# A change to a kernel

A Trainium2 kernel in Tile for eight cores. Each change is traced through the code before it is run; then its result is given, and at the end why.

## The inputs

From the reference program:

~~~python
kernel_name = 'mk_recurrent_d1_jaxref_r8_50cd53'
~~~

The reference program's inputs, by name, type and shape, before any split over the cores:

~~~text
L0_attn_hidden_states: bfloat16 [8, 512, 128]
L0_attn_Wq: bfloat16 [256, 128]
L0_attn_bq: bfloat16 [256]
L0_attn_Wk: bfloat16 [256, 128]
L0_attn_bk: bfloat16 [256]
L0_attn_Wv: bfloat16 [256, 128]
L0_attn_bv: bfloat16 [256]
L0_attn_Wo: bfloat16 [128, 256]
L0_attn_bo: bfloat16 [128]
L0_ffn_wq: bfloat16 [128, 128]
L0_ffn_wk: bfloat16 [128, 128]
L0_ffn_wv: bfloat16 [128, 128]
L0_ffn_wp: bfloat16 [128, 128]
L0_ffn_wo: bfloat16 [128, 128]
L0_ffn_ln1_g: bfloat16 [128]
L0_ffn_ln1_b: bfloat16 [128]
L0_ffn_ln2_g: bfloat16 [128]
L0_ffn_ln2_b: bfloat16 [128]
L0_ffn_sel_w: bfloat16 [128, 32]
L0_ffn_keys: bfloat16 [32, 128, 128]
L0_ffn_values: bfloat16 [32, 128, 128]
~~~

## The kernel

This version passes the check below.

~~~python
import numpy as np
import concourse.bass as bass
import concourse.tile as tile
from concourse import mybir
F32 = mybir.dt.float32
F16 = mybir.dt.float16
BF16 = mybir.dt.bfloat16
ALU = mybir.AluOpType
AF = mybir.ActivationFunctionType
AX = mybir.AxisListType
S, D, H, E = 512, 128, 16, 32
NF = 59
NKEEP = 54
R_Q = 2 * NF
R_M = R_Q + 8
NPE = 12
SHIFT = 70.0
R_OK = 1e33
def input_shard_spec():
    return {"L0_attn_hidden_states": (("core_a", "core_b", "hbm"), None, None)}
def _tables():
    f = 1.0 / 10000.0 ** (np.arange(0, D, 2, dtype=np.float64) / D)
    low = f[NKEEP:]
    n = NF - NKEEP
    lo2, hi2 = low[-1] ** 2, low[0] ** 2
    th = np.cos((2 * np.arange(n) + 1) * np.pi / (2 * n))
    nodes2 = (lo2 + hi2) / 2 + (hi2 - lo2) / 2 * th
    nodes = np.sqrt(nodes2)
    L = np.ones((n, len(low)))
    for a in range(n):
        for c in range(n):
            if c != a:
                L[a] *= (low**2 - nodes2[c]) / (nodes2[a] - nodes2[c])
    fr = np.concatenate([f[:NKEEP], nodes])
    csin = np.zeros((NF, 64))
    ccos = np.zeros((NF, 64))
    csin[:NKEEP, :NKEEP] = ccos[:NKEEP, :NKEEP] = np.eye(NKEEP)
    ccos[NKEEP:, NKEEP:] = L
    csin[NKEEP:, NKEEP:] = L * low[None, :] / nodes[:, None]
    mg = np.zeros((128, 2, 128))
    mg[:64, 0, :NF] = csin.T
    mg[64:, 0, NF:R_Q] = ccos.T
    mg[64:, 1, :NF] = ccos.T
    mg[:64, 1, NF:R_Q] = -csin.T
    ident_q = np.zeros((128, 2, 128))
    for g in range(4):
        for d in range(8):
            ident_q[32 * g + d, 0, R_Q + d] = 1.0
    tok = (4 * np.arange(128)[None, :] + np.arange(4)[:, None]).reshape(-1)
    ang = fr[:, None] * tok[None, :]
    phi = np.zeros((128, S))
    phi[:NF], phi[NF:R_Q] = np.sin(ang), np.cos(ang)
    phi[R_M] = 1.0
    rc = np.zeros((128, S))
    rs = np.zeros((128, S))
    rc[:NF] = rc[NF:R_Q] = np.cos(ang)
    rs[:NF] = rs[NF:R_Q] = np.sin(ang)
    rc[R_Q : R_Q + 8] = 1.0
    rot = np.concatenate([np.stack([rc[:, 256 * h : 256 * h + 256], rs[:, 256 * h : 256 * h + 256]], 1) for h in (0, 1)], 1)
    return mg, ident_q, phi, rot
def kernel(tc, ins, outs):
    nc = tc.nc
    out = outs[0]
    mg, ident_q, phi, rot_np = _tables()
    mgf = mg.reshape(128, 256)
    mg_hi = mgf.astype(np.float16)
    mg_lo = (mgf - mg_hi.astype(np.float64)).astype(np.float16)
    c_16 = nc.inline_tensor(
        np.concatenate([np.eye(128), mg_hi, mg_lo, ident_q.reshape(128, 256)], axis=1).astype(np.float16), name="c_16"
    )
    c_id32 = nc.inline_tensor(np.eye(128).astype(np.float32), name="c_id32")
    c_rot = nc.inline_tensor(rot_np.astype(np.float32).reshape(128, 1024), name="c_rot")
    sel = np.zeros((E, NPE, 128), np.float16)
    sel[np.arange(NPE), np.arange(NPE)] = 1.0
    c_sel = nc.inline_tensor(sel.reshape(E, NPE * 128), name="c_sel")
    c_phi = nc.inline_tensor(phi.astype(np.float16), name="c_phi")
    A = lambda n: ins["L0_attn_" + n]
    W = lambda n: ins["L0_ffn_" + n]
    v, s, g, t = nc.vector, nc.scalar, nc.gpsimd, nc.tensor
    sc8 = float(1.0 / np.sqrt(8.0))
    sc128 = float(1.0 / np.sqrt(128.0))
    with (
        tc.sbuf_pool(name="const", bufs=1) as cp,
        tc.sbuf_pool(name="work", bufs=3) as wk,
        tc.sbuf_pool(name="pbuf", bufs=4) as pb,
        tc.sbuf_pool(name="fallback", bufs=1) as fb,
        tc.psum_pool(name="ps_a", bufs=2) as psa,
        tc.psum_pool(name="ps_st", bufs=2) as pst,
        tc.psum_pool(name="ps_m", bufs=1) as psm,
        tc.psum_pool(name="ps_s", bufs=1) as pss,
        tc.manual_schedule(engines={mybir.EngineType.PE, mybir.EngineType.DVE, mybir.EngineType.Activation, mybir.EngineType.Pool}),
    ):
        s.preload_act_table_set("natural_log_exp_and_others")
        x = cp.tile([128, 4, 128], BF16, name="x")
        nc.sync.dma_start(out=x[:], in_=A("hidden_states").rearrange("o (p f) d -> p (o f) d", f=4))
        wraw = {n: cp.tile([128, 128], BF16, name="raw_" + n) for n in ("wq", "wk", "wp", "wv", "wo")}
        s.dma_start(out=wraw["wp"][:], in_=W("wp")[:, :])
        c16 = cp.tile([128, 896], F16, name="c16")
        s.dma_start(out=c16[:], in_=c_16[:, :])
        id16 = c16[:, 0:128]
        for n in ("wk", "wq"):
            s.dma_start(out=wraw[n][:], in_=W(n)[:, :])
        vecs = cp.tile([128, 4], BF16, name="vecs")
        ld = nc.sync.dma_start
        for k, n in enumerate(("ln1_g", "ln1_b")):
            ld(out=vecs[:, k : k + 1], in_=W(n).rearrange("(p o) -> p o", o=1))
        id32t = cp.tile([128, 128], F32, name="id32")
        id32 = id32t[:]
        ld(out=id32, in_=c_id32[:, :])
        kst = [cp.tile([128, 4, S], F16, name=f"kst{q}") for q in range(4)]
        aw = cp.tile([128, 3, 2, 128], BF16, name="aw")
        for k, n in enumerate(("Wq", "Wk")):
            ld(out=aw[:, k], in_=A(n).rearrange("(h p) d -> p h d", h=2))
        abq = cp.tile([128, 2, 2], BF16, name="abq")
        ld(out=abq[:, 0, :], in_=A("bq").rearrange("(h p) -> p h", h=2))
        ld(out=kst[0][:], in_=c_phi[:, :].unsqueeze(1).to_broadcast([128, 4, S]))
        rot = cp.tile([128, 2, 2, 256], F32, name="rot")
        rv = c_rot[:, :].rearrange("p (h a b) -> p h a b", h=2, a=2)
        ld(out=rot[:, 0], in_=rv[:, 0])
        ld(out=wraw["wv"][:], in_=W("wv")[:, :])
        ld(out=aw[:, 2], in_=A("Wv").rearrange("(h p) d -> p h d", h=2))
        awo = cp.tile([128, 2, 128], BF16, name="awo")
        ld(out=awo[:], in_=A("Wo").rearrange("d (h e) -> d h e", h=2))
        ld(out=abq[:, 1, :], in_=A("bv").rearrange("(h p) -> p h", h=2))
        abo = cp.tile([1, 128], BF16, name="abo")
        ld(out=abo[:], in_=A("bo").rearrange("(o d) -> o d", o=1))
        epst = cp.tile([128, 2], F32, name="epst")
        v.memset(epst[:, 0:1], 1e-5)
        v.memset(epst[:, 1:2], 1e-10)
        mhalf = cp.tile([128, 2], F32, name="mhalf")
        g.memset(mhalf[:], -0.5)
        wpsp = cp.tile([128, 4, 4, 32], BF16, name="wpsp")
        v.memset(wpsp[:], 0.0)
        wsp = cp.tile([128, 4, 4, 32], F16, name="wsp")
        g.memset(wsp[:], 0.0)
        ones = cp.tile([1, 128], BF16, name="ones")
        g.memset(ones[:], 1.0)
        vaug = cp.tile([128, 4, H, 9], F16, name="vaug")
        g.memset(vaug[:], 1.0)
        w16 = cp.tile([128, 3, 128], F16, name="w16")
        idb = cp.tile([128, 128], BF16, name="idb")
        vecf = cp.tile([128, 4], F32, name="vecf")
        g.tensor_copy(wpsp[:, :, :, 0:8], wraw["wp"][:].rearrange("p (t g d) -> p t g d", t=4, g=4))
        g.tensor_copy(w16[:, 0, :], wraw["wk"][:])
        g.tensor_copy(wsp[:, :, :, 0:8], wraw["wq"][:].rearrange("p (t g d) -> p t g d", t=4, g=4))
        g.tensor_copy(idb[:], id16)
        dummy = cp.tile([128, 512], BF16, name="dummy")
        v.memset(dummy[:], 0.0)
        idle_ps = pst.tile([128, 512], F32, name="idle_ps", tag="st")
        def warm(k):
            for _ in range(k):
                t.matmul(idle_ps[:], dummy[:, 0:128], dummy[:], start=True, stop=True)
        warm(9)
        st6 = wk.tile([128, 4, 6], F32, name="st6")
        mv = cp.tile([128, 4, 2], F32, name="mv")
        for b in range(4):
            v.bn_stats(st6[:, b, :], x[:, b, :])
        for b in range(4):
            v.bn_aggr(mv[:, b, :], st6[:, b, :])
        r12 = cp.tile([128, 2, 4], F32, name="r12")
        for k in (1, 0):
            s.activation(r12[:, k, :], mv[:, :, 1], AF.Ln, bias=epst[:, k : k + 1], scale=(1.0, 1.0 + 1e-5)[k])
            s.activation(r12[:, k, :], r12[:, k, :], AF.Exp, scale=-0.5)
        wg = cp.tile([128, 4, 256], F16, name="wg")
        wgm = cp.tile([128, 4, 4, 256], F16, name="wgm")
        v.memset(wgm[:, 0:2], 0.0)
        g.memset(wgm[:, 2:4], 0.0)
        def build_wg(q, copy):
            ps = pss.tile([128, 256], F32, name="wg_ps", tag="s")
            w = wpsp[:, q].rearrange("p g d -> p (g d)")
            t.matmul(ps[:], id16, c16[:, 640:896], start=True, stop=False)
            t.matmul(ps[:], w, c16[:, 128:384], start=False, stop=False)
            t.matmul(ps[:], w, c16[:, 384:640], start=False, stop=True)
            copy(wg[:, q], ps[:])
            for j in range(4):
                rows = slice(32 * j, 32 * j + 8)
                v.tensor_copy(wgm[rows, q, j, :], wg[rows, q, :])
        z = cp.tile([128, 4, 128], F32, name="z")
        xn16 = cp.tile([128, 4, 128], F16, name="xn16")
        nmr = cp.tile([128, 4], F32, name="nmr")
        v.tensor_copy(vecf[:, 0:2], vecs[:, 0:2])
        x1h = cp.tile([128, S], F16, name="x1h")
        x1f = cp.tile([128, S], F32, name="x1f")
        x1l = cp.tile([128, S], F16, name="x1l")
        halves = (slice(0, 256), slice(256, 512))
        zts = [psm.tile([128, 256], F32, name="zt_a", tag="m"), psa.tile([128, 256], F32, name="zt_b", tag="a")]
        v.scalar_tensor_tensor(nmr[:], mv[:, :, 0], -1.0, r12[:, 0, :], op0=ALU.mult, op1=ALU.mult)
        for b in range(4):
            v.tensor_scalar(z[:, b, :], x[:, b, :], mv[:, b, 0:1], r12[:, 1, b : b + 1], op0=ALU.subtract, op1=ALU.mult)
            t.transpose(zts[b // 2][:, 128 * (b % 2) : 128 * (b % 2) + 128], z[:, b, :], id32)
        for c, zt in zip(halves, zts):
            s.activation(x1h[:, c], zt[:], AF.Identity, scale=vecf[:, 0:1], bias=vecf[:, 1:2])
        for c, zt in zip(halves, zts):
            v.tensor_scalar(x1f[:, c], zt[:], vecf[:, 0:1], vecf[:, 1:2], op0=ALU.mult, op1=ALU.add)
        for c in halves:
            v.tensor_sub(x1l[:, c], x1f[:, c], x1h[:, c])
        build_wg(0, s.copy)
        warm(3)
        def xn16_block(b):
            s.activation(xn16[:, b, :], x[:, b, :], AF.Identity, scale=r12[:, 0, b : b + 1], bias=nmr[:, b : b + 1])
        kt = cp.tile([128, S], F16, name="kt")
        qt = [cp.tile([128, S], F16, name=f"qt{q}") for q in range(4)]
        selw = cp.tile([128, E], BF16, name="selw")
        sel16 = cp.tile([128, E], F16, name="sel16")
        ktd = nc.dram_tensor("ktd", [128, S], F16, kind="Internal")
        def k_rows(q):
            if q == 0:
                for j in range(4):
                    ld(out=kst[q][R_Q : R_Q + 8, j, :], in_=kt[8 * j : 8 * j + 8, :])
                ld(out=ktd[:, :], in_=kt[:])
            else:
                ld(out=kst[q][R_Q : R_Q + 8, :, :], in_=ktd[32 * q : 32 * q + 32, :].rearrange("(j d) c -> d j c", d=8))
        def q_proj(q, c, eng, pool=pst, tag="st"):
            ps = pool.tile([128, c.stop - c.start], F32, name="q_ps", tag=tag)
            w = wsp[:, q].rearrange("p g d -> p (g d)")
            t.matmul(ps[:], w, x1h[:, c], start=True, stop=False)
            t.matmul(ps[:], w, x1l[:, c], start=False, stop=True)
            if eng is s:
                s.activation(qt[q][:, c], ps[:], AF.Copy)
            else:
                v.tensor_copy(qt[q][:, c], ps[:])
        q_proj(0, halves[0], v, psm, "m")
        kt_ps = pst.tile([128, S], F32, name="kt_ps", tag="st")
        t.matmul(kt_ps[:], w16[:, 0, :], x1h[:], start=True, stop=False)
        t.matmul(kt_ps[:], w16[:, 0, :], x1l[:], start=False, stop=True)
        for b in range(4):
            xn16_block(b)
        s.activation(kt[:], kt_ps[:], AF.Copy)
        ld(out=kst[1][:], in_=c_phi[:, :].unsqueeze(1).to_broadcast([128, 4, S]))
        k_rows(0)
        for q in (2, 3):
            ld(out=kst[q][:], in_=c_phi[:, :].unsqueeze(1).to_broadcast([128, 4, S]))
        k_rows(1)
        def late_loads():
            for q in (2, 3):
                k_rows(q)
            ld(out=rot[:, 1], in_=rv[:, 1])
            for k, n in enumerate(("ln2_g", "ln2_b")):
                ld(out=vecs[:, 2 + k : 3 + k], in_=W(n).rearrange("(p o) -> p o", o=1))
            ld(out=selw[:], in_=W("sel_w")[:, :])
            ld(out=wraw["wo"][:], in_=W("wo")[:, :])
        acc = cp.tile([128, 4, H, 8], F16, name="acc")
        pvs = cp.tile([128, 2, 4, 2, 4, 9], F32, name="pvs")
        U = [cp.tile([128, 2, 4, 256], F16, name=f"U{q}") for q in range(4)]
        xn = cp.tile([128, 4, 128], F32, name="xn")
        unit = lambda n: (n // 16, n % 16 // 4, n % 4)
        PT, NEGM, SS = {}, {}, {}
        small = None
        def build_u(n):
            hf, q, j0 = unit(n)
            cols = slice(256 * hf, 256 * hf + 256)
            gps = [psa.tile([128, 2, 256], F32, name="g_ps", tag="a") for _ in range(2)]
            for k in range(2):
                for a in range(2):
                    t.matmul(
                        gps[k][:, a, :], wgm[:, q, j0 + k, 128 * a : 128 * (a + 1)], qt[q][:, cols], start=True, stop=True,
                    )
            for k in range(2):
                cs = wk.tile([128, 2, 256], F32, name="cs")
                v.tensor_mul(cs[:], gps[k][:], rot[:, hf])
                g.tensor_add(U[q][:, hf, j0 + k, :], cs[:, 0, :], cs[:, 1, :])
        def sample(n):
            hf, q, _ = unit(n)
            SS[n // 4] = ps = psa.tile([128, 8, 64], F32, name="ss_ps", tag="a")
            NEGM[n // 4] = wk.tile([128, 8], F32, name="negm")
            for k in range(8):
                j, b = k // 2, k % 2
                t.matmul(
                    ps[:, k, :], U[q][0:R_M, hf, j, 128 * b : 128 * (b + 1)], kst[q][0:R_M, j, 0:128:2],
                    start=True, stop=True,
                )
            v.tensor_reduce(NEGM[n // 4][:], ps[:], axis=AX.X, op=ALU.max, negate=True)
        def max_row(n):
            hf, q, _ = unit(n)
            ps = SS[n // 4][0:8, 0:2, :].rearrange("p a b -> p (a b)")
            t.transpose(ps, NEGM[n // 4][:], id32)
            mt = wk.tile([8, 128], F16, name="mt")
            v.tensor_scalar(mt[:], ps, -SHIFT / sc8, None, op0=ALU.add)
            ld(out=U[q][R_M : R_M + 1, hf].rearrange("o h (b p) -> o (h b) p", b=2), in_=mt[:])
        def scores(n):
            hf, q, j = unit(n)
            ps = pst.tile([128, 4, 256], F32, name="st_ps", tag="st")
            if 22 <= n < 31:
                t.matmul(ps[:, 0, :], dummy[:, 0:128], dummy[:, 0:256], start=True, stop=True)
            for jb in range(4):
                t.matmul(
                    ps[:, jb, :], kst[q][0 : R_M + 1, j, 128 * jb : 128 * (jb + 1)], U[q][0 : R_M + 1, hf, j, :],
                    start=True, stop=True,
                )
            PT[n] = pb.tile([128, 4, 256], BF16, name="pt")
            s.activation(PT[n][:], ps[:], AF.Exp, scale=sc8)
        def pv_of(n):
            k = 72 * (n // 4 % 2)
            return small[:, k : k + 72].rearrange("p (b h d) -> p b h d", b=2, h=4)
        def values(n):
            hf, q, j = unit(n)
            pv = pv_of(n)
            for b in range(2):
                for jb in range(4):
                    t.matmul(
                        pv[:, b, j, :], PT[n][:, jb, 128 * b : 128 * (b + 1)], vaug[:, jb, 4 * q + j, :],
                        start=jb == 0, stop=jb == 3,
                    )
        def normalize(n):
            hf, q, _ = unit(n)
            v.tensor_copy(pvs[:, hf, q].rearrange("p b h d -> p (b h d)"), pv_of(n).rearrange("p b h d -> p (b h d)"))
            rc_ = wk.tile([128, 2, 4], F32, name="rc")
            v.reciprocal(rc_[:], pvs[:, hf, q, :, :, 8])
            g.tensor_mul(
                acc[:, 2 * hf : 2 * hf + 2, 4 * q : 4 * q + 4, :], pvs[:, hf, q, :, :, 0:8],
                rc_[:].unsqueeze(3).to_broadcast([128, 2, 4, 8]),
            )
        flags = [cp.tile([1, 1], mybir.dt.int32, name=f"fl{hf}") for hf in range(2)]
        def unsafe(hf, pool, tag):
            mx = wk.tile([128, 1], F32, name="mx")
            v.tensor_reduce(mx[:], pvs[:, hf, :, :, :, 8].rearrange("p q b h -> p (q b) h"), axis=AX.XY, op=ALU.max)
            mc_ = wk.tile([128, 1], F32, name="mc_")
            v.tensor_scalar(mc_[:], mx[:], R_OK, None, op0=ALU.is_ge)
            yield
            ps = pool.tile([1, 128], F32, name="mx_ps", tag=tag)
            t.transpose(ps[:], mc_[:], id32)
            v.tensor_reduce(flags[hf][:], ps[:], axis=AX.X, op=ALU.max)
        def exact_if(hf):
            flag = nc.values_load(flags[hf][0:1, 0:1], min_val=0, max_val=1, skip_runtime_bounds_check_because="is_ge gives 0 or 1")
            with tc.If(flag > 0):
                for q in range(4):
                    with tc.For_i(0, 4, 1) as j:
                        uh = fb.tile([128, 256], F16, name="uh")
                        kh = fb.tile([128, S], F16, name="kh")
                        vh = fb.tile([128, 4, 9], F16, name="vh")
                        v.tensor_copy(uh[0:R_M], U[q][0:R_M, hf, bass.ds(j, 1), :].rearrange("p o i -> p (o i)"))
                        v.tensor_copy(kh[:], kst[q][:, bass.ds(j, 1), :].rearrange("p o i -> p (o i)"))
                        v.tensor_copy(vh[:], vaug[:, :, bass.ds(4 * q + j, 1), :].rearrange("p b o d -> p b (o d)"))
                        negm = fb.tile([128, 2], F32, name="negx")
                        for b in range(2):
                            ps = psa.tile([128, S], F32, name="sx_ps", tag="a")
                            t.matmul(ps[:], uh[0:R_M, 128 * b : 128 * (b + 1)], kh[0:R_M, :], start=True, stop=True)
                            v.tensor_reduce(negm[:, b : b + 1], ps[:], axis=AX.X, op=ALU.max, negate=True)
                        ps = psa.tile([2, 128], F32, name="mx2_ps", tag="a")
                        t.transpose(ps[:], negm[:], id32)
                        mt = fb.tile([2, 128], F16, name="mtx")
                        v.tensor_copy(mt[:], ps[:])
                        nc.sync.dma_start(out=uh[R_M : R_M + 1, :].rearrange("o (b p) -> o b p", b=2), in_=mt[:])
                        pt = fb.tile([128, 4, 256], BF16, name="ptx")
                        for c in range(2):
                            ps = psa.tile([128, 2, 256], F32, name="stx_ps", tag="a")
                            for k in range(2):
                                jb = 2 * c + k
                                t.matmul(ps[:, k, :], kh[0 : R_M + 1, 128 * jb : 128 * (jb + 1)], uh[0 : R_M + 1, :], start=True, stop=True)
                            s.activation(pt[:, 2 * c : 2 * c + 2, :], ps[:], AF.Exp, scale=sc8)
                        pv = psa.tile([128, 2, 9], F32, name="pvx", tag="a")
                        for b in range(2):
                            for jb in range(4):
                                t.matmul(pv[:, b, :], pt[:, jb, 128 * b : 128 * (b + 1)], vh[:, jb, :], start=jb == 0, stop=jb == 3)
                        rc_ = fb.tile([128, 2, 1], F32, name="rcx")
                        v.reciprocal(rc_[:], pv[:, :, 8:9])
                        ah = fb.tile([128, 2, 8], F16, name="ah")
                        v.tensor_mul(ah[:], pv[:, :, 0:8], rc_[:].to_broadcast([128, 2, 8]))
                        v.tensor_copy(acc[:, 2 * hf : 2 * hf + 2, bass.ds(4 * q + j, 1), :].rearrange("p b o d -> p b (o d)"), ah[:])
                for _ in project(hf, psa, "a", fb):
                    pass
        sout = cp.tile([128, 4, 128], F32, name="sout")
        def complex_attention():
            xt_ps = psm.tile([128, S], F16, name="xt_ps", tag="m")
            for b in range(4):
                t.transpose(xt_ps[:, 128 * b : 128 * (b + 1)], xn16[:, b, :], id16)
            xnt = cp.tile([128, S], F16, name="xnt")
            s.activation(xnt[:], xt_ps[:], AF.Copy)
            yield
            ps = psm.tile([128, 132], F32, name="mc_ps", tag="m")
            for h in range(2):
                t.matmul(ps[:, 0:128], aw[:, 0, h, :], aw[:, 1, h, :], start=h == 0, stop=h == 1)
            for h in range(2):
                t.matmul(ps[:, 128:129], aw[:, 1, h, :], abq[:, 0, h : h + 1], start=h == 0, stop=h == 1)
            mc = cp.tile([128, 128], F16, name="mc")
            s.activation(mc[:], ps[:, 0:128], AF.Copy)
            cb = cp.tile([128, 1], F32, name="cb")
            s.activation(cb[:], ps[:, 128:129], AF.Copy)
            yield
            ps = psm.tile([128, S], F32, name="tt_ps", tag="m")
            t.matmul(ps[:], mc[:], xnt[:], start=True, stop=True)
            tt = cp.tile([128, S], F16, name="tt")
            s.activation(tt[:], ps[:], AF.Identity, bias=cb[:, 0:1])
            yield
            nm = cp.tile([128, 4], F32, name="nm")
            csum = cp.tile([128, 4], F32, name="csum")
            pc = cp.tile([128, 4, S], BF16, name="pc")
            for b in range(4):
                ps = psm.tile([128, S], F32, name="sc_ps", tag="m")
                t.matmul(ps[:], tt[:, 128 * b : 128 * (b + 1)], xnt[:], start=True, stop=True)
                nmc = wk.tile([128, 1], F32, name="nmc")
                v.tensor_reduce(nmc[:], ps[:], axis=AX.X, op=ALU.max, negate=True)
                v.tensor_scalar(nm[:, b : b + 1], nmc[:], sc128, None, op0=ALU.mult)
                s.activation(pc[:, b, :], ps[:], AF.Exp, scale=sc128, bias=nm[:, b : b + 1], accum_out=csum[:, b : b + 1])
                yield
            ps = psm.tile([128, 2, 128], BF16, name="wot_ps", tag="m")
            for h in range(2):
                t.transpose(ps[:, h, :], awo[:, h, :], idb[:])
            wot = cp.tile([128, 2, 128], BF16, name="wot")
            s.activation(wot[:], ps[:], AF.Copy)
            yield
            ps = psm.tile([128, 2, 128], F32, name="nc_ps", tag="m")
            for h in range(2):
                t.matmul(ps[:, 0, :], aw[:, 2, h, :], wot[:, h, :], start=h == 0, stop=h == 1)
            for h in range(2):
                t.matmul(ps[0:1, 1, :], abq[:, 1, h : h + 1], wot[:, h, :], start=h == 0, stop=False)
            t.matmul(ps[0:1, 1, :], ones[0:1, 0:1], abo[:], start=False, stop=True)
            ncw = cp.tile([128, 128], F16, name="ncw")
            s.activation(ncw[:], ps[:, 0, :], AF.Copy)
            bor = cp.tile([1, 4, 128], BF16, name="bor")
            s.activation(bor[:], ps[0:1, 1, :].unsqueeze(1).to_broadcast([1, 4, 128]), AF.Copy)
            yield
            ps = psm.tile([128, 4, 128], F32, name="vo_ps", tag="m")
            t.matmul(ps[:].rearrange("p b d -> p (b d)"), ones[:], bor[:].rearrange("p b d -> p (b d)"), start=True, stop=False)
            for b in range(4):
                t.matmul(ps[:, b, :], xnt[:, 128 * b : 128 * (b + 1)], ncw[:], start=False, stop=b == 3)
            vo = cp.tile([128, 4, 128], F16, name="vo")
            s.activation(vo[:], ps[:], AF.Copy)
            yield
            pct = cp.tile([128, 4, S], BF16, name="pct")
            for jj in range(2):
                ps = psm.tile([128, 2, S], BF16, name="pct_ps", tag="m")
                for k in range(2):
                    for b in range(4):
                        jb = 2 * jj + k
                        t.transpose(ps[:, k, 128 * b : 128 * (b + 1)], pc[:, b, 128 * jb : 128 * (jb + 1)], idb[:])
                (s.copy if jj else v.tensor_copy)(pct[:, 2 * jj : 2 * jj + 2, :], ps[:])
                yield
            ps = psm.tile([128, 4, 128], F32, name="so_ps", tag="m")
            for b in range(4):
                for jb in range(4):
                    t.matmul(ps[:, b, :], pct[:, jb, 128 * b : 128 * (b + 1)], vo[:, jb, :], start=jb == 0, stop=jb == 3)
                if b == 1:
                    yield
            yield
            rs_ = cp.tile([128, 4], F32, name="rs_")
            v.reciprocal(rs_[:], csum[:])
            v.tensor_mul(sout[:], ps[:], rs_[:].unsqueeze(2).to_broadcast([128, 4, 128]))
        src = cp.tile([128, 4, 128], F32, name="src")
        selt = cp.tile([E, NPE * 128], F16, name="selt")
        gbc = [cp.tile([128, E, 256], F16, name=f"gbc{hf}") for hf in range(2)]
        x2 = [cp.tile([128, 256], F16, name=f"x2_{hf}") for hf in range(2)]
        gds = [nc.dram_tensor(f"gd{hf}", [E, 256], F16, kind="Internal") for hf in range(2)]
        def project(hf, pool, tag, wk=wk):
            bs = slice(2 * hf, 2 * hf + 2)
            ps = pool.tile([128, 256], F16, name="at_ps", tag=tag)
            for b in range(2):
                t.transpose(ps[:, 128 * b : 128 * (b + 1)], acc[:, 2 * hf + b].rearrange("p h d -> p (h d)"), id16)
            at = wk.tile([128, 256], F16, name="at")
            v.tensor_copy(at[:], ps[:])
            yield
            ps = pool.tile([128, 2, 128], F32, name="wo_ps", tag=tag)
            for b in range(2):
                t.matmul(ps[:, b, :], at[:, 128 * b : 128 * (b + 1)], w16[:, 2, :], start=True, stop=True)
            v.tensor_add(src[:, bs], ps[:], xn[:, bs])
            st2 = wk.tile([128, 2, 6], F32, name="st2")
            mv2 = wk.tile([128, 2, 2], F32, name="mv2")
            for b in range(2):
                v.bn_stats(st2[:, b, :], src[:, 2 * hf + b, :])
            for b in range(2):
                v.bn_aggr(mv2[:, b, :], st2[:, b, :])
            r3 = wk.tile([128, 2], F32, name="r3")
            v.tensor_scalar(r3[:], mv2[:, :, 1], 1e-5, None, op0=ALU.add)
            if hf == 0:
                g.tensor_tensor(r3[:], r3[:], mhalf[:], op=ALU.pow)
            else:
                s.activation(r3[:], r3[:], AF.Ln)
                s.activation(r3[:], r3[:], AF.Exp, scale=-0.5)
            yield
            z2 = wk.tile([128, 2, 128], F32, name="z2")
            for b in range(2):
                v.tensor_scalar(z2[:, b, :], src[:, 2 * hf + b, :], mv2[:, b, 0:1], r3[:, b : b + 1], op0=ALU.subtract, op1=ALU.mult)
            yield
            ps = pool.tile([128, 256], F32, name="z2_ps", tag=tag)
            for b in range(2):
                t.transpose(ps[:, 128 * b : 128 * (b + 1)], z2[:, b, :], id32)
            v.tensor_scalar(x2[hf][:], ps[:], vecf[:, 2:3], vecf[:, 3:4], op0=ALU.mult, op1=ALU.add)
        gts = [cp.tile([E, 256], F16, name=f"gt{hf}") for hf in range(2)]
        def gates(hf, pool, tag):
            lg_ps = pool.tile([128, 2, E], F32, name="lg_ps", tag=tag)
            for b in range(2):
                t.matmul(lg_ps[:, b, :], x2[hf][:, 128 * b : 128 * (b + 1)], sel16[:], start=True, stop=True)
            lg = wk.tile([128, 2, E], F32, name="lg")
            v.tensor_copy(lg[:], lg_ps[:])
            ex = wk.tile([128, 2, E], F32, name="ex")
            v.tensor_scalar(ex[:], lg[:], -80.0, None, op0=ALU.max)
            s.activation(ex[:], ex[:], AF.Exp, scale=-1.0)
            yield
            top = wk.tile([128, 2, 8], F32, name="top")
            for b in range(2):
                v.max(top[:, b, :], lg[:, b, :])
            v.tensor_scalar(ex[:], ex[:], 1.0, None, op0=ALU.add)
            v.reciprocal(ex[:], ex[:])
            gate = wk.tile([128, 2, E], F16, name="gate")
            for b in range(2):
                v.scalar_tensor_tensor(gate[:, b, :], lg[:, b, :], top[:, b, 3:4], ex[:, b, :], op0=ALU.is_ge, op1=ALU.mult)
            yield
            gt_ps = pool.tile([E, 256], F16, name="gt_ps", tag=tag)
            for b in range(2):
                t.transpose(gt_ps[:, 128 * b : 128 * (b + 1)], gate[:, b, :], id16)
            gt = gts[hf]
            v.tensor_copy(gt[:], gt_ps[:])
            gd = gds[hf]
            nc.sync.dma_start(out=gd[:, :], in_=gt[:])
            for lo, hi in ((0, 8), (8, 16), (16, 24), (24, 32)) if hf == 0 else ((NPE, 16), (16, 24), (24, 32)):
                nc.sync.dma_start(out=gbc[hf][:, lo:hi, :], in_=gd[lo:hi, :].unsqueeze(0).to_broadcast([128, hi - lo, 256]))
        def spread_gates(e, eng):
            ps = psa.tile([128, 2, 256], F32, name="gb_ps", tag="a")
            for k in range(2):
                t.matmul(ps[:, k, :], selt[:, 128 * (e + k) : 128 * (e + k + 1)], gts[1][:], start=True, stop=True)
            eng(gbc[1][:, e : e + 2, :], ps[:])
        mine = [cp.tile([128, 256], BF16, name=f"mine{hf}") for hf in range(2)]
        keys = cp.tile([128, E, 128], BF16, name="keys")
        vals = cp.tile([128, E, 128], BF16, name="vals")
        def load_experts():
            for q in range(8):
                sl = slice(4 * q, 4 * q + 4)
                ld(out=keys[:, sl, :], in_=W("keys")[sl].rearrange("e d h -> d e h"))
                ld(out=vals[:, sl, :], in_=W("values")[sl].rearrange("e h d -> h e d"))
        def experts(hf, tiles, ypool, ytag):
            y_ps = ypool.tile([128, 2, 128], F32, name="y_ps", tag=ytag)
            for b in range(2):
                t.matmul(
                    y_ps[:, b, :], id32, src[:, 2 * hf + b, :], start=b == 0, stop=False, skip_group_check=True,
                )
            late = None
            e0 = 0
            def second(e0, hg, per):
                for k in range(per):
                    e = e0 + k
                    for b in range(2):
                        t.matmul(
                            y_ps[:, b, :], hg[:, k, 128 * b : 128 * (b + 1)], vals[:, e, :],
                            start=False, stop=(e == E - 1), skip_group_check=True,
                        )
            for pool, tag, kinds in tiles:
                per = 2 * len(kinds)
                ps = pool.tile([128, per, 256], F32, name="h_ps", tag=tag)
                hg = pb.tile([128, 4, 256], F16, name="hg")
                hr = pb.tile([128, 4, 256], F16, name="hr")
                for k in range(per):
                    t.matmul(ps[:, k, :], keys[:, e0 + k, :], x2[hf][:], start=True, stop=True)
                for k, kind in enumerate(kinds):
                    if kind == "A":
                        s.activation(hr[:, 2 * k : 2 * k + 2, :], ps[:, 2 * k : 2 * k + 2, :], AF.Relu)
                yield
                for k, kind in enumerate(kinds):
                    sl = slice(2 * k, 2 * k + 2)
                    gb = gbc[hf][:, e0 + 2 * k : e0 + 2 * k + 2, :]
                    if kind == "D":
                        v.scalar_tensor_tensor(hg[:, sl, :], ps[:, sl, :], 0.0, gb, op0=ALU.max, op1=ALU.mult)
                    else:
                        v.tensor_mul(hg[:, sl, :], hr[:, sl, :], gb)
                if late:
                    second(*late)
                late = (e0, hg, per)
                e0 += per
                yield
            second(*late)
            assert e0 == E
            bs = slice(2 * hf, 2 * hf + 2)
            sg_ = wk.tile([128, 2, 128], F32, name="sg_")
            v.tensor_scalar(sg_[:], y_ps[:], -44.0, None, op0=ALU.max)
            s.activation(sg_[:], sg_[:], AF.Exp, scale=-1.0)
            ff = wk.tile([128, 2, 128], F32, name="ff")
            v.tensor_mul(ff[:], y_ps[:], sout[:, bs])
            s.activation(sg_[:], sg_[:], AF.Ln, bias=1.0)
            s.activation(sg_[:], sg_[:], AF.Exp, scale=-1.0)
            v.tensor_mul(ff[:], ff[:], sg_[:])
            v.tensor_add(mine[hf][:].rearrange("p (f d) -> p f d", f=2), ff[:], x[:, bs])
            yield
        done = object()
        step = lambda it: next(it, done)
        def drain(it):
            while step(it) is not done:
                pass
        cx = complex_attention()
        LEAD = 10
        pj0, pj1 = project(0, psm, "m"), project(1, pss, "s")
        gt0, gt1 = gates(0, psm, "m"), gates(1, pss, "s")
        un0, un1 = unsafe(0, psm, "m"), unsafe(1, psa, "a")
        full = slice(0, S)
        build_u(0)
        q_proj(1, full, s)
        build_wg(1, s.copy)
        step(cx)
        warm(1)
        build_u(2)
        q_proj(2, full, s)
        build_wg(2, s.copy)
        step(cx)
        warm(1)
        build_u(4)
        step(cx)
        q_proj(3, full, s)
        build_wg(3, s.copy)
        g.tensor_copy(w16[:, 1, :], wraw["wv"][:])
        build_u(6)
        warm(1)
        sample(3)
        step(cx)
        warm(2)
        max_row(3)
        late_loads()
        v_ps = pst.tile([128, 4, 128], F32, name="v_ps", tag="st")
        for b in range(4):
            t.matmul(v_ps[:, b, :], x1h[:, 128 * b : 128 * (b + 1)], w16[:, 1, :], start=True, stop=True)
        s.activation(vaug[:, :, :, 0:8], v_ps[:].rearrange("p b (h d) -> p b h d", d=8), AF.Copy)
        build_u(8)
        warm(2)
        step(cx)
        q_proj(0, halves[1], s)
        small = pss.tile([128, 512], F32, name="small", tag="s")
        for n in range(-1, 33):
            m = n + LEAD
            if n == 32:
                exact_if(0)
            if n + 1 < 32:
                scores(n + 1)
            if m % 4 == 2 and m < 38:
                max_row(m - 3)
            if n >= 1:
                values(n - 1)
                if n % 4 == 0:
                    normalize(n - 1)
            if m % 4 == 1 and m < 36:
                sample(m - 2)
            if m % 2 == 0 and m < 32:
                build_u(m)
            if n % 2 == 1 and 0 < n < 21:
                step(cx)
            if n == 4:
                for b in range(4):
                    g.tensor_scalar(xn[:, b, :], x[:, b, :], mv[:, b, 0:1], r12[:, 0, b : b + 1], op0=ALU.subtract, op1=ALU.mult)
                v.tensor_copy(vecf[:, 2:4], vecs[:, 2:4])
                g.tensor_copy(w16[:, 2, :], wraw["wo"][:])
                g.tensor_copy(sel16[:], selw[:])
                load_experts()
                ld(out=selt[:], in_=c_sel[:, :])
            if n in (20, 22):
                step(un0)
            if n in (21, 23, 24, 25):
                step(pj0)
            if n == 26:
                drain(pj0)
            if n in (27, 28, 30):
                step(gt0)
        drain(gt0)
        drain(cx)
        ST4 = (pst, "st")
        ex0 = experts(0, [(*ST4, "DA")] * 8, psm, "m")
        ex1 = experts(1, [(*ST4, "AA")] * 2 + [(*ST4, "DA")] * 6, pss, "s")
        step(un1)
        step(pj1)
        step(ex0)
        step(un1)
        while step(pj1) is not done:
            step(ex0)
            step(ex0)
        exact_if(1)
        while step(gt1) is not done:
            step(ex0)
            step(ex0)
        drain(ex0)
        step(ex1)
        for e in range(0, NPE, 2):
            spread_gates(e, v.tensor_copy if e % 6 == 2 else s.copy)
            if e % 4 == 2:
                step(ex1)
                step(ex1)
        drain(ex1)
        every = [cp.tile([128, 8, 256], BF16, name=f"every{hf}") for hf in range(2)]
        ov = out.rearrange("r (p f) d -> p r f d", p=128)
        with tc.collective(replica_groups=[list(range(8))], shared_outs=[every[0][:], every[1][:]], sems=2) as cc:
            for hf in range(2):
                inc = cc.remote_dma_broadcast_einops(every[hf][:], mine[hf][:], remote_sem=cc.sems[hf], repeat="R p f -> S p R f")
                cc.wait_inc(cc.sems[hf], inc, acquire=[every[hf][:]])
                nc.sync.dma_start(
                    out=ov[:, :, 2 * hf : 2 * hf + 2, :].rearrange("p r f d -> p r (f d)"), in_=every[hf][:]
                )
~~~

## The check

Each version is built for the chip and then run in the instruction-level simulator with its race detector on. The run must end, and the outputs must be finite and agree with the reference within bounds. A version can fail by a data race, a semaphore race, a deadlock, NaN or inf, wrong values, a read of memory that it has not written, or a refusal by the build. The simulator fills memory that was never written with NaN and refuses most reads of bytes that still belong to an earlier tile. Tile gives a tile its slot at its first write; tiles of one tag take their slots in the order in which the code first writes them, while other ready work may be reordered; a deadlock over slots is found when the kernel is built.

## Change 1, to the kernel above

~~~diff
--- before.py
+++ after.py
@@ -509,7 +509,7 @@
             for k in range(2):
                 t.matmul(ps[:, k, :], selt[:, 128 * (e + k) : 128 * (e + k + 1)], gts[1][:], start=True, stop=True)
             eng(gbc[1][:, e : e + 2, :], ps[:])
-        mine = [cp.tile([128, 256], BF16, name=f"mine{hf}") for hf in range(2)]
+        mine = [cp.tile([128, 128], BF16, name=f"mine{blk}") for blk in range(4)]
         keys = cp.tile([128, E, 128], BF16, name="keys")
         vals = cp.tile([128, E, 128], BF16, name="vals")
         def load_experts():
@@ -517,58 +517,82 @@
                 sl = slice(4 * q, 4 * q + 4)
                 ld(out=keys[:, sl, :], in_=W("keys")[sl].rearrange("e d h -> d e h"))
                 ld(out=vals[:, sl, :], in_=W("values")[sl].rearrange("e h d -> h e d"))
-        def experts(hf, tiles, ypool, ytag):
-            y_ps = ypool.tile([128, 2, 128], F32, name="y_ps", tag=ytag)
-            for b in range(2):
-                t.matmul(
-                    y_ps[:, b, :], id32, src[:, 2 * hf + b, :], start=b == 0, stop=False, skip_group_check=True,
-                )
-            late = None
-            e0 = 0
-            def second(e0, hg, per):
-                for k in range(per):
-                    e = e0 + k
-                    for b in range(2):
-                        t.matmul(
-                            y_ps[:, b, :], hg[:, k, 128 * b : 128 * (b + 1)], vals[:, e, :],
-                            start=False, stop=(e == E - 1), skip_group_check=True,
-                        )
-            for pool, tag, kinds in tiles:
-                per = 2 * len(kinds)
-                ps = pool.tile([128, per, 256], F32, name="h_ps", tag=tag)
-                hg = pb.tile([128, 4, 256], F16, name="hg")
-                hr = pb.tile([128, 4, 256], F16, name="hr")
-                for k in range(per):
-                    t.matmul(ps[:, k, :], keys[:, e0 + k, :], x2[hf][:], start=True, stop=True)
-                for k, kind in enumerate(kinds):
-                    if kind == "A":
-                        s.activation(hr[:, 2 * k : 2 * k + 2, :], ps[:, 2 * k : 2 * k + 2, :], AF.Relu)
-                yield
-                for k, kind in enumerate(kinds):
-                    sl = slice(2 * k, 2 * k + 2)
-                    gb = gbc[hf][:, e0 + 2 * k : e0 + 2 * k + 2, :]
-                    if kind == "D":
-                        v.scalar_tensor_tensor(hg[:, sl, :], ps[:, sl, :], 0.0, gb, op0=ALU.max, op1=ALU.mult)
+        class Stream:
+            LAG = 3
+            KINDS = "DAADAADA"
+            def __init__(self):
+                self.units = [(blk, u) for blk in range(4) for u in range(8)]
+                self.queue, self.todo, self.later, self.n, self.banks = [], [], [], 0, []
+            def bank(self):
+                if not self.banks:
+                    if self.n % 3 == 2:
+                        self.banks = [psa.tile([128, 4, 128], F32, name="h_ps", tag="a")]
                     else:
-                        v.tensor_mul(hg[:, sl, :], hr[:, sl, :], gb)
-                if late:
-                    second(*late)
-                late = (e0, hg, per)
-                e0 += per
-                yield
-            second(*late)
-            assert e0 == E
-            bs = slice(2 * hf, 2 * hf + 2)
-            sg_ = wk.tile([128, 2, 128], F32, name="sg_")
-            v.tensor_scalar(sg_[:], y_ps[:], -44.0, None, op0=ALU.max)
-            s.activation(sg_[:], sg_[:], AF.Exp, scale=-1.0)
-            ff = wk.tile([128, 2, 128], F32, name="ff")
-            v.tensor_mul(ff[:], y_ps[:], sout[:, bs])
-            s.activation(sg_[:], sg_[:], AF.Ln, bias=1.0)
-            s.activation(sg_[:], sg_[:], AF.Exp, scale=-1.0)
-            v.tensor_mul(ff[:], ff[:], sg_[:])
-            v.tensor_add(mine[hf][:].rearrange("p (f d) -> p f d", f=2), ff[:], x[:, bs])
-            yield
+                        two = pst.tile([128, 2, 4, 128], F32, name="h2_ps", tag="st")
+                        self.banks = [two[:, 0], two[:, 1]]
+                    self.n += 1
+                k = self.banks.pop(0)
+                return k if isinstance(k, bass.AP) else k[:]
+            def first(self, kind=None, gated=True):
+                blk, u = self.units.pop(0)
+                hf, c = blk // 2, slice(128 * (blk % 2), 128 * (blk % 2) + 128)
+                kind = kind or self.KINDS[u]
+                ps = self.bank()
+                hg = pb.tile([128, 4, 128], F16, name="hg", bufs=8)
+                hr = None
+                for k in range(4):
+                    t.matmul(ps[:, k, :], keys[:, 4 * u + k, :], x2[hf][:, c], start=True, stop=True)
+                if kind == "A":
+                    hr = pb.tile([128, 4, 128], F16, name="hr", bufs=8)
+                    s.activation(hr[:], ps, AF.Relu)
+                self.todo.append((blk, u, ps, hr, hg))
+                if gated:
+                    self.gate()
+            def gate(self):
+                while self.todo:
+                    blk, u, ps, hr, hg = self.todo.pop(0)
+                    gb = gbc[blk // 2][:, 4 * u : 4 * u + 4, 128 * (blk % 2) : 128 * (blk % 2) + 128]
+                    if hr is None:
+                        v.scalar_tensor_tensor(hg[:], ps, 0.0, gb, op0=ALU.max, op1=ALU.mult)
+                    else:
+                        v.tensor_mul(hg[:], hr[:], gb)
+                    self.queue.append((blk, u, hg))
+            def second(self):
+                blk, u, hg = self.queue.pop(0)
+                if u == 0:
+                    self.y = psm.tile([128, 128], F32, name="y_ps", tag="m")
+                    t.matmul(self.y[:], id32, src[:, blk, :], start=True, stop=False)
+                for k in range(4):
+                    t.matmul(self.y[:], hg[:, k, :], vals[:, 4 * u + k, :], start=False, stop=u == 7 and k == 3)
+                for f in [f for f in self.later if f[0] == u]:
+                    f[1]()
+                    self.later.remove(f)
+                if u == 7:
+                    self.final(blk)
+            def final(self, blk):
+                sg_ = wk.tile([128, 128], F32, name="sg_")
+                v.tensor_scalar(sg_[:], self.y[:], -44.0, None, op0=ALU.max)
+                s.activation(sg_[:], sg_[:], AF.Exp, scale=-1.0)
+                ff = wk.tile([128, 128], F32, name="ff")
+                v.tensor_mul(ff[:], self.y[:], sout[:, blk, :])
+                s.activation(sg_[:], sg_[:], AF.Ln, bias=1.0)
+                s.activation(sg_[:], sg_[:], AF.Exp, scale=-1.0)
+                def rest():
+                    v.tensor_mul(ff[:], ff[:], sg_[:])
+                    v.tensor_add(mine[blk][:], ff[:], x[:, blk, :])
+                if blk == 3:
+                    rest()
+                else:
+                    self.later.append((2, rest))
+            def step(self, k=1):
+                for _ in range(k):
+                    if self.units:
+                        self.first()
+                    if len(self.queue) > self.LAG or not self.units and self.queue:
+                        self.second()
+            def drain(self):
+                while self.units or self.queue:
+                    self.step()
         done = object()
         step = lambda it: next(it, done)
         def drain(it):
@@ -578,7 +602,7 @@
         LEAD = 10
         pj0, pj1 = project(0, psm, "m"), project(1, pss, "s")
         gt0, gt1 = gates(0, psm, "m"), gates(1, pss, "s")
-        un0, un1 = unsafe(0, psm, "m"), unsafe(1, psa, "a")
+        un0, un1 = unsafe(0, psm, "m"), unsafe(1, pss, "s")
         full = slice(0, S)
         build_u(0)
         q_proj(1, full, s)
@@ -637,44 +661,41 @@
                 g.tensor_copy(sel16[:], selw[:])
                 load_experts()
                 ld(out=selt[:], in_=c_sel[:, :])
-            if n in (20, 22):
+            if n in (18, 20):
                 step(un0)
-            if n in (21, 23, 24, 25):
+            if n in (17, 19, 21, 22):
                 step(pj0)
-            if n == 26:
+            if n == 23:
                 drain(pj0)
-            if n in (27, 28, 30):
+            if n in (23, 24, 26):
                 step(gt0)
         drain(gt0)
         drain(cx)
-        ST4 = (pst, "st")
-        ex0 = experts(0, [(*ST4, "DA")] * 8, psm, "m")
-        ex1 = experts(1, [(*ST4, "AA")] * 2 + [(*ST4, "DA")] * 6, pss, "s")
+        st = Stream()
         step(un1)
         step(pj1)
-        step(ex0)
+        st.step()
         step(un1)
         while step(pj1) is not done:
-            step(ex0)
-            step(ex0)
+            st.step(2)
         exact_if(1)
         while step(gt1) is not done:
-            step(ex0)
-            step(ex0)
-        drain(ex0)
-        step(ex1)
+            st.step(2)
+        while st.units[0][0] < 2:
+            st.step()
         for e in range(0, NPE, 2):
+            if e in (0, 4, 8):
+                st.first("A", gated=False)
+            if st.queue:
+                st.second()
             spread_gates(e, v.tensor_copy if e % 6 == 2 else s.copy)
             if e % 4 == 2:
-                step(ex1)
-                step(ex1)
-        drain(ex1)
-        every = [cp.tile([128, 8, 256], BF16, name=f"every{hf}") for hf in range(2)]
+                st.gate()
+        st.drain()
+        every = [cp.tile([128, 8, 128], BF16, name=f"every{blk}") for blk in range(4)]
         ov = out.rearrange("r (p f) d -> p r f d", p=128)
-        with tc.collective(replica_groups=[list(range(8))], shared_outs=[every[0][:], every[1][:]], sems=2) as cc:
-            for hf in range(2):
-                inc = cc.remote_dma_broadcast_einops(every[hf][:], mine[hf][:], remote_sem=cc.sems[hf], repeat="R p f -> S p R f")
-                cc.wait_inc(cc.sems[hf], inc, acquire=[every[hf][:]])
-                nc.sync.dma_start(
-                    out=ov[:, :, 2 * hf : 2 * hf + 2, :].rearrange("p r f d -> p r (f d)"), in_=every[hf][:]
-                )
+        with tc.collective(replica_groups=[list(range(8))], shared_outs=[e[:] for e in every], sems=4) as cc:
+            for blk in range(4):
+                inc = cc.remote_dma_broadcast_einops(every[blk][:], mine[blk][:], remote_sem=cc.sems[blk], repeat="R p f -> S p R f")
+                cc.wait_inc(cc.sems[blk], inc, acquire=[every[blk][:]])
+                nc.sync.dma_start(out=ov[:, :, blk, :], in_=every[blk][:])
~~~

### Trace

1. The diff, hunk by hunk.
   - `mine` becomes four [128,128] BF16 tiles instead of two [128,256].
   - The generator `experts` becomes class `Stream`: 32 units (4 blocks × 8 groups of 4 experts), banks from `psa` tag "a" and `pst` tag "st", `hg`/`hr` [128,4,128] F16 with bufs=8, accumulator `y_ps` in `psm` tag "m", and a deferred `rest`.
   - `un1` moves from `psa`/"a" to `pss`/"s".
   - The steps of `un0`, `pj0` and `gt0` move to earlier n.
   - The tail loops are rewritten around `st`.
   - The collective uses four `every` tiles [128,8,128] and four semaphores.

2. PSUM space. `ps_a` has 2 bufs of one bank. `ps_st` has 2 bufs sized to the maximum tile: `st_ps` [128,4,256] F32 is 4 KiB, two banks, so four banks. `ps_m` and `ps_s` add one each, for 8. The new `h2_ps` [128,2,4,128] F32 is 4 KiB, `h_ps` 2 KiB, and `y_ps` 512 B. The total stays at 8.

3. SBUF. In `pbuf`, the tags are `pt`, `hg` and `hr`. `pt` is 2 KiB × 4. The old `hg` and `hr` are 2 KiB × 4 each, 16 KiB together; the new ones are 1 KiB × 8 each, again 16 KiB. `mine` holds 4 × 256 B against 2 × 512 B, and `every` 4 × 2 KiB against 2 × 4 KiB. In `wk`, `sg_` and `ff` shrink. There is no growth.

4. The moved half-0 schedule. Who writes `pvs[:, 0]` before `unsafe(0)` reads it? `normalize(n - 1)` runs at n = 4, 8, 12, 16 for units 3, 7, 11, 15. `unit(15)` is hf 0, q 3, so all of half 0 is normalized at n = 16. `project(0)` first reads `acc[:, 0..1]` at n = 17, after that. `unsafe(0)` starts at n = 18. Both reads follow the last write.

5. Tag "m" between the interleaved generators. At n = 17 `pj0` allocates `at_ps`, transposes, copies, and yields. At n = 18 `un0` computes `mc_`. At n = 19 `pj0` allocates `wo_ps`, with reads finished by `tensor_add` before its yield. At n = 20 `un0` allocates `mx_ps` and reads it at once. At n = 21 comes z2, then at n = 22 `z2_ps` and x2, which ends `pj0`. Each "m" tile's last reader is emitted in the same step, so these do not straddle.

6. `cx` also uses "m" and steps at odd n from 1 to 19 inclusive. Its straddling tile is `so_ps`, held over two yields and read after the second. Count the yields: xt 1, mc 2, tt 3, sc four give 7, wot 8, nc 9, vo 10, pct two give 12, so at b == 1 gives 13, so end gives 14, and call 15 finishes. The calls before the loop are after `build_wg(1)`, after `build_wg(2)`, after `build_u(4)`, after `sample(3)`, and after `build_u(8)`: 5. In the loop n = 1, 3, ..., 19 give 10. Total 15, so the last call, n = 19, reads `so_ps`.

7. When is `so_ps` first written? Call 13 writes blocks 0 and 1 at n = 15, call 14 writes 2 and 3 at n = 17, and call 15 at n = 19 emits the two DVE operations that release it. Now `step(pj0)` at n = 17 comes after `step(cx)` in the same iteration. It first writes `at_ps`, tag "m", bufs 1, while `so_ps` still has its last reader in the future. Does something between release it?

8. Follow the queues under `manual_schedule` for PE, DVE, Activation and Pool. The PE order is `so_ps` matmuls, then `at_ps` transposes at n = 17, which need the only "m" slot. The slot frees after `v.tensor_mul(sout[:], ps[:], ...)`, emitted at n = 19 on DVE. On DVE, `v.tensor_copy(at[:], ps[:])` from n = 17 stands ahead of that `tensor_mul`, and it needs the transposes. So the transposes wait for `tensor_mul`, which is behind `tensor_copy(at)`, which waits for the transposes.

9. Does the count in step 6 hold? The pre-loop calls: `step(cx)` after `build_wg(1, s.copy)`, after `build_wg(2, s.copy)`, after `build_u(4)`, after `sample(3)`'s line, after `warm(2)` following `build_u(8)`. That is five. The generator calls: 1 xt; 2 mc; 3 tt; 4 to 7 sc; 8 wot; 9 nc; 10 vo; 11 and 12 pct; 13 the first half of so; 14 the second half; 15 the final. In call 13 the loop yields inside b == 1; call 14 resumes with b = 2, 3 and yields. The condition `n % 2 == 1 and 0 < n < 21` gives ten odd values, the last 19. The old code stepped `un0` at n = 20 and `pj0` at 21, exactly after call 15. This agrees with the old schedule's timing, and the new n = 17 falls before it.

10. Could the order in the code avoid the cycle? `un0` at n = 18 only touches SBUF. `at_ps` is a different tile from `so_ps` with the same tag; tiles of one tag get slots in code order, so `at_ps` waits for the release of `so_ps`. That release depends on every accessor of `so_ps`, including the DVE multiply emitted at n = 19. With the engines held in program order, the cycle of step 8 closes on every schedule. Even with DVE free to reorder, the PE order alone would not block it: `tensor_mul` needs only the `so_ps` matmuls and `csum`. The manual schedule lists both PE and DVE, which removes that freedom.

11. Remaining places: `y_ps`. `second` at u == 0 allocates tag "m"; the last reader of the previous one is the `ff` multiply in `final`, emitted before the next allocation. It closes.

12. Bank use by `Stream`. An ungated `first("A", gated=False)` has its relu read emitted at once, and the three ungated units take halves of `pst` tiles, so they hold none of the "a" slots that `spread_gates` takes. `two` is split over consecutive units, with no later pst tile between its halves. At block 1, `while st.units[0][0] < 2` leaves 16 units; three ungated ones follow, and `drain` takes 13. Block 2 u 0..2 read experts 0..11, matching `NPE`, with `gate` after `spread_gates` at e = 2, 6, 10. It closes.

13. `un1` and `pj1` share "s": `at_ps` is copied in its own step before `mx_ps`. `small` had its last read in `normalize(31)` at n = 32. In the collective each `blk` has its own semaphore and acquire. No fault there.

14. Forecast: the single "m" slot is requested by `at_ps` at n = 17 while `so_ps` is held until n = 19, and the two program orders close a cycle that the build's slot check would meet first.

Verdict before the run: it deadlocks (chance of passing: 4 in 100).

### Result

The version deadlocked.

~~~text
concourse.bass_interp.DeadlockException: Deadlock detected!
Tile at_ps_1036 (needed by I-1037, InstMatmult from kernel.py::448) is waiting for a slot of tag 'm' of pool 'ps_m' (bufs=1); all of that tag's slots are held by so_ps_969.
If the tiles on a line above must be live at the same time, raise bufs= for their tag or give some of them another tag.
Core 0, ins I-1038, InstMatmult from kernel.py::448 deadlocked waiting for instruction I-1037, InstMatmult from kernel.py::448 to start in instruction I-1038
Core 0, ins I-1040, InstTensorCopy from kernel.py::450 deadlocked waiting for instruction I-1037, InstMatmult from kernel.py::448 to complete in instruction I-1040
Core 0, ins I-1040, InstTensorCopy from kernel.py::450 deadlocked waiting for instruction I-1038, InstMatmult from kernel.py::448 to complete in instruction I-1040
Core 0, ins I-1042, InstMatmult from kernel.py::286 deadlocked waiting for instruction I-1038, InstMatmult from kernel.py::448 to start in instruction I-1042
Core 0, ins I-1043, InstMatmult from kernel.py::286 deadlocked waiting for instruction I-1042, InstMatmult from kernel.py::286 to start in instruction I-1043
Core 0, ins I-1044, InstMatmult from kernel.py::286 deadlocked waiting for instruction I-1043, InstMatmult from kernel.py::286 to start in instruction I-1044
Core 0, ins I-1045, InstMatmult from kernel.py::286 deadlocked waiting for instruction I-1044, InstMatmult from /opt
~~~

## Trying a fix

Steps 7 and 8 found it: `at_ps_1036` (kernel.py::448) needs the one `ps_m` slot held by `so_ps_969`, while copy I-1040 (kernel.py::450) stands ahead of the releasing `tensor_mul`. The repair starts `pj0` at n = 19, after the last `step(cx)`. The message's last line is cut.

~~~diff
--- before.py
+++ after.py
@@ -664,5 +664,5 @@
             if n in (18, 20):
                 step(un0)
-            if n in (17, 19, 21, 22):
+            if n in (19, 20, 21, 22):
                 step(pj0)
             if n == 23:
~~~

At n = 19 the code emits the multiply of `so_ps` before the `at_ps` transposes, so the slot frees. At n = 20 `mx_ps` and then `wo_ps` each have their readers in the same step. The four calls still end at n = 22, before `gt0` at 23. PSUM and SBUF totals stay put. The untested risk is a hidden fault in `Stream` or the four-way collective; the trace's counts for them hold. Chance of passing: 87 in 100.

The patched version passed the check.

The pass confirms that starting `pj0` at n = 19, behind that iteration's `step(cx)`, cures the fault; the patched version was not run on a chip. The patch gives up the changed version's placement of `pj0`'s first two calls at n = 17 and 19, which become 19 and 20. The rest of the change stays. `Stream` and the four-way collective passed only as part of the whole, so no hunk is proven alone.

## Why change 1 failed

The rule comes from the pool's declaration and the manual schedule: with `bufs=1`, a second tile of tag "m" takes its slot only after every use of the first, and PE and DVE keep their written order. A last use written later than the next tile's first write is fatal when it also stands, in an engine's order, behind work that needs the next tile. Here `v.tensor_copy(at[:], ps[:])` stood on DVE ahead of the `tensor_mul` that frees `so_ps`. In the passing kernel `pj0` began at n = 21 and `un0` took its "m" tile at n = 22, both after call 15 of `cx`.

On a chip. The build stops while the instructions are being ordered, so no program exists and nothing reaches a chip.

The trace in hindsight. The forecast was right, by the true cause, and steps 6 to 8 decided it. Step 7 is loose: of its two DVE operations only the multiply reads `so_ps` and releases it, while the reciprocal reads `csum`. The failing run stopped too early to settle the checks of steps 11 to 13. The patched version's pass is consistent with them.

To carry over. When a generator's steps are moved earlier under a manual schedule, list by iteration the last reader of every tile that shares its one-slot PSUM tag, and check whether it is emitted before the moved code's first write to that tag. Where it is not, check that no engine holds it behind work that needs the new tile.
